# Second-layer bias of the first graph network carried inside the aggregation matmul, with the loads, clears and waits that go with it

A Trainium2 kernel in raw Bass, reviewed for correctness before it was run.

## The reference

~~~python
import numpy as np
import jax
import jax.numpy as jnp
def _softmax(x, axis=-1):
    return jax.nn.softmax(x, axis=axis)
def _gelu(x):
    return jax.nn.gelu(x, approximate=True)
def _silu(x):
    return jax.nn.silu(x)
def _sigmoid(x):
    return jax.nn.sigmoid(x)
def _layernorm(x, axis=-1, eps=1e-5):
    m = jnp.mean(x, axis=axis, keepdims=True)
    v = jnp.var(x, axis=axis, keepdims=True)
    return (x - m) / jnp.sqrt(v + eps)
def _scatter_add(tgt, idx, src, axis=0):
    return tgt.at[idx].add(src)
def _segment_sum(src, seg, n):
    return jax.ops.segment_sum(src, seg, n)
kernel_name = 'mk_adj_preln_d2_adj_256_7b9207'
def setup_inputs(seed: int = 0):
    np.random.seed(seed)
    _w = jnp.asarray
    def _rec_inputs():
        import jax
        import jax.numpy as jnp
        _gk = jax.random.key(seed)
        x = -8.015e-05 + 0.9999 * jax.random.normal(jax.random.fold_in(_gk, 1), (16, 1024, 256), jnp.float32)
        _w = (1.0 + jnp.arange(1024, dtype=jnp.float32)) ** -0.5
        _w = _w / _w.mean()
        _pij = jnp.clip(0.00390625 * _w[:, None] * _w[None, :], 0.0, 1.0)
        _a = jax.random.uniform(jax.random.fold_in(_gk, 2), (16, 1024, 1024)) < _pij
        _a = jnp.logical_or(_a, jnp.swapaxes(_a, -1, -2))
        _a = jnp.logical_or(_a, jnp.eye(1024, dtype=bool))
        _af = _a.astype(jnp.float32)
        _af = _af * jax.random.uniform(jax.random.fold_in(_gk, 3), (16, 1024, 1024), jnp.float32, 0.05, 0.999837)
        adj = _af
        return x, adj
    x, adj = _rec_inputs()
    def _L0_gnn_setup():
        import jax, jax.numpy as jnp
        import numpy as np
        GROUPS = [list(range(25)), [0, 1, 2, 3, 4, 5, 6, 7, 8], [0, 9, 10, 11, 12, 13, 14], [6, 7, 8, 12, 13, 14], [3, 4, 5, 9, 10, 11]]
        B, N, D_IN, D_HID = (8192, 25, 256, 512)
        def _graph_conv(x, adj, W, b):
            n = adj.shape[-1]
            A = adj + jnp.eye(n, dtype=adj.dtype)
            deg = jnp.sum(A, axis=-1)
            deg_safe = jnp.where(deg == 0, 1.0, deg)
            dinv = jnp.where(deg == 0, 0.0, deg_safe ** (-0.5))
            norm_adj = dinv[:, :, None] * A * dinv[:, None, :]
            support = jnp.einsum('bnd,de->bne', x, W)
            out = jnp.einsum('bnm,bme->bne', norm_adj, support) + b
            return jax.nn.relu(out)
        key = jax.random.key(seed)
        ks = jax.random.split(key, 7)
        s1 = float(np.sqrt(6.0 / (D_IN + D_HID)))
        s2 = float(np.sqrt(6.0 / (D_HID + D_IN)))
        return {'x': jax.random.normal(ks[0], (B, N, D_IN), dtype=jnp.float32), 'adj': jax.random.uniform(ks[1], (B, N, N), dtype=jnp.float32), 'W1': jax.random.uniform(ks[2], (5, D_IN, D_HID), jnp.float32, -s1, s1), 'b1': jnp.zeros((5, D_HID), dtype=jnp.float32), 'W2': jax.random.uniform(ks[3], (5, D_HID, D_IN), jnp.float32, -s2, s2), 'b2': jnp.zeros((5, D_IN), dtype=jnp.float32), 'fusion_w': jnp.ones((5,), dtype=jnp.float32)}
    _L0_gnn_all = _L0_gnn_setup()
    _L0_gnn_in = {k: v for k, v in _L0_gnn_all.items() if k in ('W1', 'b1', 'W2', 'b2', 'fusion_w', )}
    del _L0_gnn_all
    def _L1_gnn_setup():
        import jax, jax.numpy as jnp
        import numpy as np
        from jax import lax
        DIM = 256
        EPS = 1e-05
        def _bn(h, g, b, m, v):
            scale = g / jnp.sqrt(v + EPS)
            return h * scale[None, :, None] + (b - m * scale)[None, :, None]
        def _conv1d(h, w, pad):
            return lax.conv_general_dilated(h, w, window_strides=(1,), padding=[(pad, pad)], dimension_numbers=('NCH', 'OIH', 'NCH'))
        key = jax.random.key(seed)
        ks = jax.random.split(key, 16)
        bs, n, d = (16, 2048, DIM)
        s = 0.05
        return {'x': jax.random.normal(ks[0], (bs, n, d), jnp.float32), 'mask': jnp.ones((bs, n, n), jnp.float32), 'w_se': jax.random.normal(ks[1], (3, d), jnp.float32) * s, 'b_se': jnp.zeros((3,), jnp.float32), 'conv1_w': jax.random.normal(ks[2], (d, d, 1), jnp.float32) * s, 'bn1_g': jnp.ones((d,), jnp.float32), 'bn1_b': jnp.zeros((d,), jnp.float32), 'bn1_m': jnp.zeros((d,), jnp.float32), 'bn1_v': jnp.ones((d,), jnp.float32), 'conv2_w': jax.random.normal(ks[3], (d, d, 17), jnp.float32) * s, 'bn2_g': jnp.ones((d,), jnp.float32), 'bn2_b': jnp.zeros((d,), jnp.float32), 'bn2_m': jnp.zeros((d,), jnp.float32), 'bn2_v': jnp.ones((d,), jnp.float32), 'w_msg': jax.random.normal(ks[4], (d, d), jnp.float32) * s, 'b_msg': jnp.zeros((d,), jnp.float32), 'w_ih': jax.random.normal(ks[5], (3 * d, 2 * d), jnp.float32) * s, 'b_ih': jnp.zeros((3 * d,), jnp.float32), 'w_hh': jax.random.normal(ks[6], (3 * d, d), jnp.float32) * s, 'b_hh': jnp.zeros((3 * d,), jnp.float32)}
    _L1_gnn_all = _L1_gnn_setup()
    _L1_gnn_in = {k: v for k, v in _L1_gnn_all.items() if k in ('w_se', 'b_se', 'conv1_w', 'bn1_g', 'bn1_b', 'bn1_m', 'bn1_v', 'conv2_w', 'bn2_g', 'bn2_b', 'bn2_m', 'bn2_v', 'w_msg', 'b_msg', 'w_ih', 'b_ih', 'w_hh', 'b_hh', )}
    del _L1_gnn_all
    return {
        "x": x,
        "adj": adj,
        "L0_gnn_W1": _L0_gnn_in["W1"],
        "L0_gnn_b1": _L0_gnn_in["b1"],
        "L0_gnn_W2": _L0_gnn_in["W2"],
        "L0_gnn_b2": _L0_gnn_in["b2"],
        "L0_gnn_fusion_w": _L0_gnn_in["fusion_w"],
        "L1_gnn_w_se": _L1_gnn_in["w_se"],
        "L1_gnn_b_se": _L1_gnn_in["b_se"],
        "L1_gnn_conv1_w": _L1_gnn_in["conv1_w"],
        "L1_gnn_bn1_g": _L1_gnn_in["bn1_g"],
        "L1_gnn_bn1_b": _L1_gnn_in["bn1_b"],
        "L1_gnn_bn1_m": _L1_gnn_in["bn1_m"],
        "L1_gnn_bn1_v": _L1_gnn_in["bn1_v"],
        "L1_gnn_conv2_w": _L1_gnn_in["conv2_w"],
        "L1_gnn_bn2_g": _L1_gnn_in["bn2_g"],
        "L1_gnn_bn2_b": _L1_gnn_in["bn2_b"],
        "L1_gnn_bn2_m": _L1_gnn_in["bn2_m"],
        "L1_gnn_bn2_v": _L1_gnn_in["bn2_v"],
        "L1_gnn_w_msg": _L1_gnn_in["w_msg"],
        "L1_gnn_b_msg": _L1_gnn_in["b_msg"],
        "L1_gnn_w_ih": _L1_gnn_in["w_ih"],
        "L1_gnn_b_ih": _L1_gnn_in["b_ih"],
        "L1_gnn_w_hh": _L1_gnn_in["w_hh"],
        "L1_gnn_b_hh": _L1_gnn_in["b_hh"],
    }
def reference(x, adj, L0_gnn_W1, L0_gnn_b1, L0_gnn_W2, L0_gnn_b2, L0_gnn_fusion_w, L1_gnn_w_se, L1_gnn_b_se, L1_gnn_conv1_w, L1_gnn_bn1_g, L1_gnn_bn1_b, L1_gnn_bn1_m, L1_gnn_bn1_v, L1_gnn_conv2_w, L1_gnn_bn2_g, L1_gnn_bn2_b, L1_gnn_bn2_m, L1_gnn_bn2_v, L1_gnn_w_msg, L1_gnn_b_msg, L1_gnn_w_ih, L1_gnn_b_ih, L1_gnn_w_hh, L1_gnn_b_hh):
    import jax
    import jax.numpy as jnp
    def _L0_gnn_ref(x, adj, W1, b1, W2, b2, fusion_w):
        import jax, jax.numpy as jnp
        import numpy as np
        GROUPS = [list(range(25)), [0, 1, 2, 3, 4, 5, 6, 7, 8], [0, 9, 10, 11, 12, 13, 14], [6, 7, 8, 12, 13, 14], [3, 4, 5, 9, 10, 11]]
        B, N, D_IN, D_HID = (8192, 25, 256, 512)
        def _graph_conv(x, adj, W, b):
            n = adj.shape[-1]
            A = adj + jnp.eye(n, dtype=adj.dtype)
            deg = jnp.sum(A, axis=-1)
            deg_safe = jnp.where(deg == 0, 1.0, deg)
            dinv = jnp.where(deg == 0, 0.0, deg_safe ** (-0.5))
            norm_adj = dinv[:, :, None] * A * dinv[:, None, :]
            support = jnp.einsum('bnd,de->bne', x, W)
            out = jnp.einsum('bnm,bme->bne', norm_adj, support) + b
            return jax.nn.relu(out)
        norm_w = jax.nn.softmax(fusion_w)
        fused = jnp.zeros_like(x)
        for g, idx_list in enumerate(GROUPS):
            idx = jnp.asarray(idx_list)
            x_g = x[:, idx, :]
            adj_g = adj[:, idx][:, :, idx]
            h = _graph_conv(x_g, adj_g, W1[g], b1[g])
            out_g = _graph_conv(h, adj_g, W2[g], b2[g])
            fused = fused.at[:, idx, :].add(norm_w[g] * out_g)
        return fused
    def _L1_gnn_ref(x, mask, w_se, b_se, conv1_w, bn1_g, bn1_b, bn1_m, bn1_v, conv2_w, bn2_g, bn2_b, bn2_m, bn2_v, w_msg, b_msg, w_ih, b_ih, w_hh, b_hh):
        import jax, jax.numpy as jnp
        import numpy as np
        from jax import lax
        DIM = 256
        EPS = 1e-05
        def _bn(h, g, b, m, v):
            scale = g / jnp.sqrt(v + EPS)
            return h * scale[None, :, None] + (b - m * scale)[None, :, None]
        def _conv1d(h, w, pad):
            return lax.conv_general_dilated(h, w, window_strides=(1,), padding=[(pad, pad)], dimension_numbers=('NCH', 'OIH', 'NCH'))
        d = x.shape[-1]
        xc = jnp.transpose(x, (0, 2, 1))
        h = _bn(_conv1d(xc, conv1_w, 0), bn1_g, bn1_b, bn1_m, bn1_v)
        h = jax.nn.relu(h)
        h = _bn(_conv1d(h, conv2_w, 8), bn2_g, bn2_b, bn2_m, bn2_v)
        x_conv = jnp.transpose(jax.nn.relu(h + xc), (0, 2, 1))
        s = x @ w_se.T + b_se
        sq = jnp.sum(s * s, axis=-1)
        dist = sq[:, :, None] + sq[:, None, :] - 2.0 * jnp.einsum('bnd,bmd->bnm', s, s)
        A = jnp.exp(-dist) * mask
        msg = jax.nn.relu(x @ w_msg.T + b_msg)
        x_nmp = jnp.einsum('bnm,bmd->bnd', A, msg)
        x_in = jnp.concatenate([x_conv, x_nmp], axis=-1)
        gi = x_in @ w_ih.T + b_ih
        gh = x @ w_hh.T + b_hh
        gi_r, gi_z, gi_n = (gi[..., :d], gi[..., d:2 * d], gi[..., 2 * d:])
        gh_r, gh_z, gh_n = (gh[..., :d], gh[..., d:2 * d], gh[..., 2 * d:])
        r = jax.nn.sigmoid(gi_r + gh_r)
        z = jax.nn.sigmoid(gi_z + gh_z)
        nn_ = jnp.tanh(gi_n + r * gh_n)
        return (1.0 - z) * nn_ + z * x
    h = jnp.maximum(_layernorm(x, axis=-1), 0.0)
    x = x + _L0_gnn_ref(h, adj, L0_gnn_W1, L0_gnn_b1, L0_gnn_W2, L0_gnn_b2, L0_gnn_fusion_w)
    h = jnp.maximum(_layernorm(x, axis=-1), 0.0)
    x = x + _L1_gnn_ref(h, adj, L1_gnn_w_se, L1_gnn_b_se, L1_gnn_conv1_w, L1_gnn_bn1_g, L1_gnn_bn1_b, L1_gnn_bn1_m, L1_gnn_bn1_v, L1_gnn_conv2_w, L1_gnn_bn2_g, L1_gnn_bn2_b, L1_gnn_bn2_m, L1_gnn_bn2_v, L1_gnn_w_msg, L1_gnn_b_msg, L1_gnn_w_ih, L1_gnn_b_ih, L1_gnn_w_hh, L1_gnn_b_hh)
    return x
_drawn_inputs = setup_inputs
def setup_inputs(seed=0):
    import zlib
    import numpy as np
    out = dict(_drawn_inputs(seed))
    spreads = {'L0_gnn_b1': (0.0, 0.8),
     'L0_gnn_b2': (0.0, 2.0),
     'L0_gnn_fusion_w': (1.0, 0.6),
     'L1_gnn_b_se': (0.0, 2.0),
     'L1_gnn_bn1_g': (1.0, 0.2),
     'L1_gnn_bn1_b': (0.0, 0.1),
     'L1_gnn_bn1_m': (0.0, 0.1),
     'L1_gnn_bn1_v': (1.0, 0.6),
     'L1_gnn_bn2_g': (1.0, 0.2),
     'L1_gnn_bn2_b': (0.0, 0.456),
     'L1_gnn_bn2_m': (0.0, 0.372),
     'L1_gnn_bn2_v': (1.0, 0.6),
     'L1_gnn_b_msg': (0.0, 0.1),
     'L1_gnn_b_ih': (0.0, 0.287),
     'L1_gnn_b_hh': (0.0, 0.375)}
    factors = {'L0_gnn_W1': 7.016, 'L0_gnn_W2': 5.856}
    for name, (base, spread) in spreads.items():
        noise = np.random.default_rng([zlib.crc32(name.encode()), seed]).standard_normal(out[name].shape)
        drawn = base * np.exp(spread * noise) if base else spread * noise
        out[name] = jnp.asarray(drawn.astype(out[name].dtype))
    for name, factor in factors.items():
        out[name] = (out[name] * factor).astype(out[name].dtype)
    return out
~~~

## The kernel before

This version passed the check below.

Parts that the change does not touch are left out, as marked.

~~~python
from contextlib import ExitStack
import concourse.bass as bass
from concourse import mybir
F32 = mybir.dt.float32
F16 = mybir.dt.float16
BF16 = mybir.dt.bfloat16
ALU = mybir.AluOpType
ACT = mybir.ActivationFunctionType
AX = mybir.AxisListType
P = 128
HALF = 512
WSCALE = 16.0
ASCALE = 256.0
EPS = 1e-5
NODES = 25
GROUPS = [list(range(25)), list(range(9)), [0, 9, 10, 11, 12, 13, 14],
          [6, 7, 8, 12, 13, 14], [3, 4, 5, 9, 10, 11]]
RUN = [(min(g), max(g) - min(g) + 1) for g in GROUPS]
NG = len(GROUPS)
SLOT = 32
PER = P // SLOT
PAIRS = [(0, 0), (0, 1), (1, 0), (1, 1), (0, 2), (2, 0)]
def wait(engine, sem, value):
    if isinstance(value, int) and value <= 0:
        return
    engine.wait_ge(sem, value)
def build(nc, x, adj_t, adj_head, l0_w1, l0_w2, l0_b1, l0_b2, fusion_w, masks, eye_d, weights, cols_d, row_d, out):
    B, N, D = x.shape
    HID = l0_w1.shape[-1]
    C = D // P
    HC = HID // P
    T = N // P
    H = N // HALF
    Q = B // PER
    TAPS = 17
    FOUR = 4
    V = N // FOUR
    PAD = 2
    ADJ_RING = 4
    ROWS = NODES + 3
    MW = D + 3
    OFF_CONV1 = 0
    OFF_MSG = OFF_CONV1 + C * D
    OFF_IH = OFF_MSG + C * MW
    OFF_HH = OFF_IH + 2 * C * 3 * D
    OFF_E0 = OFF_HH + C * 3 * D
    OFF_TAPS = OFF_E0 + C * D
    BLOCK = 4 * D
    EE, EO, OE, OO, SE, GE, SO, GO, GT = range(9)
    PLAIN = 6
    WCHUNK = 2 * -(-OFF_TAPS // (2 * PLAIN))
    SPLITS = PLAIN + 9 * C
    EARLY = PLAIN + 4
    assert weights.shape[1] == OFF_TAPS + 4 * C * BLOCK and H == 2 and C == 2 and T == 8 and TAPS == 17
    with ExitStack() as ctx:
        def sem(name):
            return ctx.enter_context(nc.semaphore(name))
        def keep(name, shape, dt):
            return ctx.enter_context(nc.sbuf_tensor(name, shape, dt))
        w_hi = keep("w_hi", [P, OFF_TAPS + 9 * C * BLOCK], F16)
        w_lo = keep("w_lo", [P, OFF_TAPS + 9 * C * BLOCK], F16)
        eye = keep("eye", [P, P], F32)
        eye_b = keep("eye_b", [P, P], BF16)
        cols = keep("cols", [P, 28], F32)
        bn_scale = keep("bn_scale", [P, 4], F32)
        bn_psum = keep("bn_psum", [P, 4], F32)
        bn_shift = keep("bn_shift", [P, 4], F32)
        gate_b = keep("gate_b", [P, 6], F32)
        row_b = keep("row_b", [P, MW], F32)
        half_neg = keep("half_neg", [P, 4 * NG], F32)
        ps = ctx.enter_context(nc.psum_tensor("ps", [P, 8, HALF], F32))
        xrow = keep("xrow", [P, T, D], F32)
        x_in = sem("x_loaded")
        xnew = nc.dram_tensor("xnew", [B, ROWS, D], F32).ap()
        l0_first = sem("l0_adj_mask_eye_loaded")
        l0_small = sem("l0_small_loaded")
        l0_x = sem("l0_x_loaded")
        l0_w1_in = sem("l0_w1_loaded")
        l0_w2_in = [sem(f"l0_w2_loaded{g}") for g in range(NG)]
        w_in = [sem(f"w_raw_loaded{i}") for i in range(4)]
        w_summed = sem("w_summed")
        zeroed = sem("l0_zeroed")
        chain = sem("dve_chain")
        deg_ready = sem("deg_ready")
        pool_dinv = sem("pool_dinv")
        b_ready = sem("l0_b_ready")
        pe_nt = sem("pe_nt")
        nt_ready = sem("nt_ready")
        var0_ready = sem("var0_ready")
        pool_rstd0 = sem("pool_rstd0")
        h0_ready = sem("h0_ready")
        pe_agg1 = sem("pe_agg1")
        g_ready = sem("g_ready")
        pe_w1 = sem("pe_w1")
        h2_ready = sem("h2_ready")
# ... lines 96 to 118 left out
            sp.dma_start(xrow[ROWS // FOUR:P, 0:FOUR, :], x[b, ROWS:HALF, :].rearrange("(p r) d -> p r d", r=FOUR)).then_inc(x_in, 16)
            sp.dma_start(xrow[:, FOUR:2 * FOUR, :], x[b, HALF:N, :].rearrange("(p r) d -> p r d", r=FOUR)).then_inc(x_in, 16)
        with ExitStack() as l0:
            def sb(name, shape, dt=F32):
                return l0.enter_context(nc.sbuf_tensor(name, shape, dt))
            x0 = sb("x0", [P, Q, D])
            h0 = sb("h0", [P, Q, D])
            A = sb("A", [P, Q, P])
            AM = sb("AM", [P, NG, Q, P])
            NT = sb("NT", [P, NG, Q, P])
            mask = sb("mask", [P, NG, P])
            rowmask = sb("rowmask", [P, NG])
            W = sb("W", [P, NG, C * HID])
            W1 = W[:].rearrange("p g (c h) -> p g c h", c=C)
            W2 = W[:].rearrange("p g (c d) -> p g c d", c=HC)
            w_raw = sb("w_raw", [P, 4, WCHUNK])
            w_sum = h0[:].rearrange("p q d -> p (q d)")
            b1 = sb("b1", [P, NG, HC])
            b2 = sb("b2", [1, NG, D])
            ones = sb("ones", [1, P])
            fus = sb("fus", [P, NG])
            fmx = sb("fmx", [P, 1])
            fex = sb("fex", [P, NG])
            fsum = sb("fsum", [P, 2])
            rw = sb("rw", [P, NG])
            deg = sb("deg", [P, NG, Q])
            nz = sb("nz", [P, NG, Q])
            dinv = sb("dinv", [P, NG, Q])
            dm = sb("dm", [P, NG, Q])
            st0 = sb("st0", [P, Q, 6])
            mv0 = sb("mv0", [P, Q, 2])
            rs0 = sb("rs0", [P, Q])
            nm0 = sb("nm0", [P, Q])
            at = [C * B * sum(n for _, n in RUN[:g]) for g in range(NG + 1)]
            aggregated = sb("aggregated", [P, max(at[NG], 2 * Q * D)])
            gT = [aggregated[:, at[g]:at[g + 1]].rearrange("p (c n) -> p c n", c=C) for g in range(NG)]
            h2 = [sb(f"h2{g}", [P, HC, B * RUN[g][1]]) for g in range(NG)]
            s2T = sb("s2T", [P, 2, C, B, SLOT])
            S2 = AM[:].rearrange("p g q n -> p (g q n)")[:, 0:2 * Q * D].rearrange("p (s q d) -> p s q d", s=2, q=Q)
            r2 = aggregated[:, 0:2 * Q * D].rearrange("p (s q d) -> p s q d", s=2, q=Q)
            acc = sb("acc", [P, Q, D])
            def piece(i):
                if i < PLAIN:
                    lo, n = i * WCHUNK, min(WCHUNK, OFF_TAPS - i * WCHUNK)
                    return w_raw[:, i % 4, 0:n], slice(lo, lo + n)
                block = (i - PLAIN) % 9
                lo = OFF_TAPS + (i - PLAIN) * BLOCK
                held = {GE: EE, SO: OO, GO: OE}.get(block, block)
                src = w_sum if block in (SE, GT) else w_raw[:, (PLAIN + held) % 4, 0:BLOCK]
                return src, slice(lo, lo + BLOCK)
            def turn(k):
                return [("split", k, SE), ("add", k, GT), ("split", k, GE), ("split", k, SO), ("split", k, GO), ("split", k, GT)]
            LATE = {0: turn(0)[:5], 1: turn(0)[5:], 2: [("split", 1, block) for block in (EE, EO, OE, OO)],
                    3: [("add", 1, block) for block in (SE, GE, SO, GO)], 4: turn(1)[:3], NG + 1: turn(1)[3:]}
            first_late = PLAIN + 9
            LATE_HIGH = [range(EARLY, first_late), range(first_late, first_late + 4),
                         range(first_late + 4, first_late + 8), range(first_late + 8, SPLITS), ()]
            with nc.Block() as block:
                @block.sync
                def _(sp):
                    sp.dma_start(mask[:], masks[:, 0:NG * P].rearrange("p (g n) -> p g n", g=NG)).then_inc(l0_first, 16)
                    sp.dma_start(eye[:], eye_d).then_inc(l0_first, 16)
                    sp.wait_ge(zeroed, 1)
                    for j in range(PER):
                        lo = SLOT * j
                        sp.dma_start(A[lo:lo + NODES, :, lo:lo + NODES],
                                     adj_head.rearrange("(q j) n m -> j n q m", j=PER)[j]).then_inc(l0_first, 16)
                    sp.wait_ge(zeroed, 2)
                    for j in range(PER):
                        lo = SLOT * j
                        sp.dma_start(x0[lo:lo + ROWS, :, :],
                                     x[:, 0:ROWS, :].rearrange("(q j) n d -> j n q d", j=PER)[j]).then_inc(l0_x, 16)
                    sp.dma_start(rowmask[:], masks[:, NG * P:]).then_inc(l0_small, 16)
                    sp.dma_start(cols[:], cols_d).then_inc(l0_small, 16)
                    sp.dma_start(row_b[:], row_d.partition_broadcast(P)).then_inc(l0_small, 16)
                    sp.dma_start(fus[:], fusion_w.partition_broadcast(P)).then_inc(l0_small, 16)
                    sp.dma_start(b1[:], l0_b1.rearrange("p (g h) -> p g h", g=NG)).then_inc(l0_small, 16)
                    sp.dma_start(b2[:], l0_b2.rearrange("(a g) d -> a g d", a=1)).then_inc(l0_small, 16)
                    for g in range(NG):
                        sp.dma_start(W1[:, g], l0_w1[g].rearrange("(c p) h -> p c h", p=P)).then_inc(l0_w1_in, 16)
                    for i in range(PLAIN + 4 * C):
                        if i < PLAIN + 4:
                            wait(sp, w_used, i - 3)
                            lo = i * WCHUNK if i < PLAIN else OFF_TAPS + (i - PLAIN) * BLOCK
                            n = min(WCHUNK, OFF_TAPS - lo) if i < PLAIN else BLOCK
                        else:
                            block = i - PLAIN - 4
                            if block == EE:
                                sp.wait_ge(w_used, PLAIN + GE + 1)
                            elif block == OE:
                                sp.wait_ge(w_used, PLAIN + GO + 1)
                            else:
                                sp.wait_ge(w_summed, 5)
                            lo, n = OFF_TAPS + (i - PLAIN) * BLOCK, BLOCK
                        sp.dma_start(w_raw[:, i % 4, 0:n], weights[:, lo:lo + n]).then_inc(w_in[i % 4], 16)
                    load_rest(sp, 0)
                    sp.wait_ge(xnew_ready, 1)
                    for j in range(PER):
                        sp.dma_start(xnew.rearrange("(q j) n d -> j n q d", j=PER)[j],
                                     acc[SLOT * j:SLOT * j + ROWS, :, :]).then_inc(xnew_stored, 16)
                    sp.wait_ge(xnew_stored, 16 * PER)
                    load_new(sp, 0)
                @block.gpsimd
                def _(pool):
                    nc.gpsimd.memset(A[:], 0.0).then_inc(zeroed, 1)
                    nc.gpsimd.memset(x0[:], 0.0).then_inc(zeroed, 1)
                    nc.gpsimd.memset(half_neg[:], -0.5).then_inc(half_set, 1)
                    nc.gpsimd.memset(s2T[:], 0.0).then_inc(zeroed, 1)
                    nc.gpsimd.memset(ones[:], 1.0).then_inc(zeroed, 1)
                    pool.wait_ge(half_set, 1)
                    pool.wait_ge(deg_ready, 1)
                    nc.gpsimd.tensor_tensor(dinv[:].rearrange("p g q -> p (g q)"), deg[:].rearrange("p g q -> p (g q)"),
                                            half_neg[:], ALU.pow).then_inc(pool_dinv, 1)
                    pool.wait_ge(var0_ready, 1)
                    nc.gpsimd.tensor_tensor(rs0[:], rs0[:], half_neg[:, 0:Q], ALU.pow).then_inc(pool_rstd0, 1)
                    pool.wait_ge(var_bn, 1)
                    nc.gpsimd.tensor_tensor(bn_scale[:], bn_scale[:], half_neg[:, 0:4], ALU.pow).then_inc(pool_bn, 1)
                @block.vector
                def _(dve):
                    step = [0]
                    def link(ins):
                        step[0] += 1
                        ins.then_inc(chain, 1)
                        dve.wait_ge(chain, step[0])
                    dve.wait_ge(l0_first, 16 * (2 + PER))
                    link(nc.vector.tensor_tensor(A[:], A[:], eye[:].unsqueeze(1).to_broadcast([P, Q, P]), ALU.add))
                    for g in range(NG):
                        last = nc.vector.tensor_tensor(AM[:, g], A[:], mask[:, g].unsqueeze(1).to_broadcast([P, Q, P]), ALU.mult)
                    link(last)
                    link(nc.vector.tensor_reduce(deg[:], AM[:], AX.X, ALU.add))
# ... lines 249 to 251 left out
                    link(nc.vector.tensor_scalar(nz[:], nz[:], -1.0, 1.0, ALU.mult, ALU.add))
                    dve.wait_ge(l0_x, 16 * PER)
                    for q in range(Q):
                        last = nc.vector.bn_stats(st0[:, q], x0[:, q])
# ... lines 256 to 259 left out
                    nc.vector.tensor_scalar(rs0[:], mv0[:, :, 1], EPS, None, ALU.add).then_inc(var0_ready, 1)
                    dve.wait_ge(l0_small, 16 * 6)
                    nc.vector.tensor_scalar(bn_scale[:, 0:2], cols[:, 6:8], EPS, None, ALU.add)
                    nc.vector.tensor_scalar(bn_scale[:, 2:4], cols[:, 14:16], EPS, None, ALU.add).then_inc(var_bn, 1)
                    dve.wait_ge(pool_dinv, 1)
                    link(nc.vector.tensor_tensor(dinv[:], dinv[:], nz[:], ALU.mult))
                    nc.vector.tensor_tensor(dm[:], dinv[:], rowmask[:].unsqueeze(2).to_broadcast([P, NG, Q]), ALU.mult)
                    link(nc.vector.tensor_tensor(AM[:].rearrange("p g q n -> p (g q) n"), AM[:].rearrange("p g q n -> p (g q) n"),
                                                 dinv[:].rearrange("p g q -> p (g q)").unsqueeze(2).to_broadcast([P, NG * Q, P]), ALU.mult))
                    nc.vector.tensor_copy(eye_b[:], eye[:]).then_inc(b_ready, 1)
                    dve.wait_ge(pool_rstd0, 1)
# ... lines 271 to 274 left out
                    for g in range(NG):
                        dve.wait_ge(pe_nt, g + 1)
                        nc.vector.tensor_tensor(NT[:, g], ps[:, g, :].rearrange("p (q n) -> p q n", q=Q),
                                                dm[:, g].unsqueeze(2).to_broadcast([P, Q, P]), ALU.mult).then_inc(nt_ready, 1)
                    link(nc.vector.tensor_reduce(fmx[:], fus[:], AX.X, ALU.max))
                    nc.vector.tensor_scalar(fus[:], fus[:], fmx[:], None, ALU.subtract).then_inc(fus_max, 1)
# ... lines 281 to 295 left out
                    def split(i):
                        src, dst = piece(i)
                        dve.wait_ge(w_split, i + 1)
                        nc.vector.scalar_tensor_tensor(w_lo[:, dst], src, WSCALE, w_hi[:, dst],
                                                       ALU.mult, ALU.subtract).then_inc(w_used, 1)
                    def slot(block):
                        return w_raw[:, (PLAIN + block) % 4, 0:BLOCK]
                    def add(k, block):
                        n = (SE, GE, SO, GO, GT).index(block)
                        dst, one, two, used = ((w_sum, slot(EE), slot(EO), OO + 1), (slot(EE), slot(EE), slot(OO), OO + 1),
                                               (slot(OO), slot(OO), slot(OE), OO + 1), (slot(OE), slot(OE), slot(EO), OO + 1),
                                               (w_sum, w_sum, slot(OO), SE + 1))[n]
                        dve.wait_ge(w_used, PLAIN + 9 * k + used)
                        wait(dve, w_summed, 5 * k + n if block != GT else 5 * k + 4)
                        nc.vector.tensor_tensor(dst, one, two, ALU.add).then_inc(w_summed, 1)
                    for i in range(EARLY):
                        split(i)
                    dve.wait_ge(g_ready, NG * C)
                    for block in (SE, GE, SO, GO):
                        add(0, block)
                    def weights_beside(g):
                        for kind, k, block in LATE.get(g, ()):
                            if kind == "add":
                                add(k, block)
                            else:
                                split(PLAIN + 9 * k + block)
                    dve.wait_ge(zeroed, 4)
                    def slots(g):
                        lo, n = RUN[g]
                        for d in range(C):
                            i = g * C + d
                            dve.wait_ge(pe_w2, i + 1)
                            if g >= 2:
                                dve.wait_ge(pe_s2, 2 * (g - 1))
                            nc.vector.tensor_copy(s2T[:, g % 2, d, :, lo:lo + n],
                                                  ps[:, 5 + i % 3, 0:B * n].rearrange("p (b n) -> p b n", n=n)).then_inc(s2t_ready, 1)
                    def rows(g):
                        for k in range(2):
                            i = 2 * g + k
                            dve.wait_ge(pe_s2, i + 1)
                            if g >= 2:
                                dve.wait_ge(pe_agg2, 2 * (g - 1))
                            nc.vector.tensor_copy(S2[:, g % 2, 2 * k:2 * k + 2, :],
                                                  ps[:, i % 2, :].rearrange("p (q d) -> p q d", q=2)).then_inc(s2_ready, 1)
                    def fuse(g):
                        dve.wait_ge(relu2, 2 * g + 2)
                        if g == 0:
                            dve.wait_ge(h0_ready, 1)
                            nc.vector.tensor_tensor(acc[:], x0[:], r2[:, 0], ALU.add).then_inc(acc_done, 1)
                        else:
                            dve.wait_ge(acc_done, g)
                            ins = nc.vector.tensor_tensor(acc[:], acc[:], r2[:, g % 2], ALU.add)
                            ins.then_inc(xnew_ready if g == NG - 1 else acc_done, 1)
# ... lines 349 to 357 left out
                def _(act):
                    def high(i):
                        src, dst = piece(i)
                        block = (i - PLAIN) % 9
                        if i < PLAIN or block < 4:
                            item = i if i < PLAIN else PLAIN + (i - PLAIN) // 9 * 4 + block
                            act.wait_ge(w_in[item % 4], 16 * (item // 4 + 1))
                        else:
                            act.wait_ge(w_summed, (i - PLAIN) // 9 * 5 + block - 3)
                        nc.scalar.activation(w_hi[:, dst], src, ACT.Copy, scale=WSCALE).then_inc(w_split, 1)
                    act.wait_ge(fus_max, 1)
                    nc.scalar.activation(fex[:], fus[:], ACT.Exp).then_inc(fus_ready, 1)
                    for i in range(NG * C):
                        g, c = divmod(i, C)
                        act.wait_ge(pe_agg1, i + 1)
                        nc.scalar.activation(gT[g][:, c, :], ps[:, 5 + i % 3, 0:B * RUN[g][1]], ACT.Copy).then_inc(g_ready, 1)
                        if i >= NG * C - 4:
                            high(i - (NG * C - 4))
                    for i in range(NG * HC):
# ... lines 377 to 382 left out
                        if hc == HC - 1:
                            act.dma_start(W2[:, g], l0_w2[g].rearrange("(c p) d -> p c d", p=P)).then_inc(l0_w2_in[g], 16)
                    act.wait_ge(rw_ready, 1)
                    for i in range(NG * 2):
# ... lines 387 to 393 left out
                        nc.scalar.activation(r2[:, g % 2, 2 * k:2 * k + 2, :],
                                             ps[:, 2 + i % 3, :].rearrange("p (q d) -> p q d", q=2),
                                             ACT.Relu, scale=rw[:, g:g + 1]).then_inc(relu2, 1)
                @block.tensor
                def _(pe):
                    pe.wait_ge(b_ready, 1)
                    pe.wait_ge(chain, 9)
                    for g in range(NG):
                        for q in range(Q):
                            last = nc.tensor.transpose(ps[:, g, q * P:(q + 1) * P], AM[:, g, q], eye[:])
                        last.then_inc(pe_nt, 1)
                    pe.wait_ge(h0_ready, 1)
                    for i in range(NG * C):
# ... lines 407 to 410 left out
                        for q in range(Q):
                            last = nc.tensor.matmul(ps[:, 5 + i % 3, q * PER * n:(q + 1) * PER * n].rearrange("p (j n) -> p j n", n=n),
                                                    h0[:, q, c * P:(c + 1) * P],
                                                    NT[:, g, q].rearrange("p (j n) -> p j n", n=SLOT)[:, :, lo:lo + n],
                                                    start=True, stop=True)
                        last.then_inc(pe_agg1, 1)
                    pe.wait_ge(l0_w1_in, 16 * NG)
                    for i in range(NG * HC):
# ... lines 419 to 423 left out
                        for c in range(C):
                            last = nc.tensor.matmul(ps[:, i % 5, 0:n], W1[:, g, c, hc * P:(hc + 1) * P], gT[g][:, c, :],
                                                    start=(c == 0), stop=(c == C - 1))
                        last.then_inc(pe_w1, 1)
                    def second(g):
                        n = B * RUN[g][1]
                        pe.wait_ge(l0_w2_in[g], 16)
                        for d in range(C):
                            i = g * C + d
                            wait(pe, s2t_ready, i - 2)
                            for hc in range(HC):
                                last = nc.tensor.matmul(ps[:, 5 + i % 3, 0:n], W2[:, g, hc, d * P:(d + 1) * P], h2[g][:, hc, :],
                                                        start=(hc == 0), stop=(hc == HC - 1))
                            last.then_inc(pe_w2, 1)
                    def to_rows(g):
                        pe.wait_ge(s2t_ready, C * (g + 1))
                        for k in range(2):
                            i = 2 * g + k
                            wait(pe, s2_ready, i - 1)
                            for q in range(2):
                                for d in range(C):
                                    src = s2T[:, g % 2, d, (2 * k + q) * PER:(2 * k + q + 1) * PER, :].rearrange("p b n -> p (b n)")
                                    last = nc.tensor.transpose(ps[:, i % 2, q * D + d * P:q * D + (d + 1) * P], src, eye[:])
                            last.then_inc(pe_s2, 1)
                    def aggregate(g):
                        for k in range(2):
                            i = 2 * g + k
                            pe.wait_ge(s2_ready, i + 1)
                            wait(pe, relu2, i - 2)
                            for q in range(2):
                                dst = ps[:, 2 + i % 3, q * D:(q + 1) * D]
                                nc.tensor.matmul(dst, NT[:, g, 2 * k + q], S2[:, g % 2, 2 * k + q], start=True, stop=False)
                                last = nc.tensor.matmul(dst, ones[0:1, :], b2[0:1, g, :], start=False, stop=True)
                            last.then_inc(pe_agg2, 1)
                    pe.wait_ge(g_ready, NG * C)
                    pe.wait_ge(h2_ready, NG * HC)
                    pe.wait_ge(zeroed, 4)
                    for g in range(NG + 2):
                        if g < NG:
                            second(g)
                        if 1 <= g <= NG:
                            to_rows(g - 1)
                        if g >= 2:
                            aggregate(g - 2)
        def sb(name, shape, dt=F32):
            return ctx.enter_context(nc.sbuf_tensor(name, shape, dt))
        evac = sb("evac", [P, 4, HALF])
        mix = sb("mix", [P, 5, V + 1])
        shifted = sb("shifted", [P, 2, V + 1])
        h_hi = sb("h_hi", [P, 2, C, N], F16)
        h_lo = sb("h_lo", [P, 2, C, N], F16)
        X01, X23, X02, XALL, X31 = range(4, 9)
        seq_hi = sb("seq_hi", [P, C, 9, V + 2 * PAD], F16)
        seq_lo = sb("seq_lo", [P, C, 9, V + 2 * PAD], F16)
        mf = sb("mf", [P, 4, D])
# ... lines 479 to 485 left out
        RS = sb("RS", [P, T, P], BF16)
        LS = sb("LS", [P, T, P], BF16)
        RT = sb("RT", [P, N], BF16)
        LT = sb("LT", [P, N], BF16)
        E = sb("E", [P, 2, HALF])
# ... lines 491 to 574 left out
        BANK_MSG = (6, 7, 2, 3)
        BANK_OUT = (1, 0, 4, 5)
        BANK_STACK = (6, 7)
        BANK_DIST = (6, 7)
        BANK_NMP = ((4, 5), (0, 1))
        BANK_H = (6, 7, 2, 3)
        BANK_HN, BANK_R, BANK_Z, BANK_IN = (6, 7), (2, 3), (4, 5), (0, 1)
        PIECES = H * T
        PRODUCTS = {"Pe": (EE, True, 0, V), "Re": (EO, False, 2, V + 1), "Te": (SE, True, X02, V),
                    "Po": (OE, False, 1, V + 1), "Ro": (OO, False, 3, V + 1), "To": (SO, False, X31, V),
                    "Pg": (GE, True, X01, V), "Rg": (GO, False, X23, V + 1), "Tg": (GT, True, XALL, V)}
        ORDER = [(name, k) for k in range(C) for name in ("Pe", "Re", "Ro", "Po")] + \
                [(name, k) for name in ("Te", "To", "Rg", "Pg", "Tg") for k in range(C)]
        FINISH = [name for name, k in ORDER if k == C - 1]
        PLACE = [{"Pe": (p, 0), "Te": (p, V), "Re": (0, 0), "Ro": (2, 0), "Po": (4 - p, 0), "To": (0, 0),
                  "Rg": (2, 0), "Pg": (p, 0), "Tg": (p, V)} for p in (1, 3)]
        STEPS = 15
# ... lines 592 to 596 left out
        def batches(engine, body):
            body(0, 0, 0, False)
            with engine.Fori(0, B // 2 - 1) as j:
                body(2 * j + 1, 1, j, False)
                body(2 * j + 2, 0, j + 1, False)
            body(B - 1, 1, B // 2 - 1, True)
        def first(b):
            return isinstance(b, int) and b == 0
# ... lines 605 to 656 left out
        def _(pool):
            def norm(b):
                pool.wait_ge(ln_var, b + 1)
                nc.gpsimd.tensor_tensor(rstd[:], rstd[:], half_neg[:, 0:T], ALU.pow).then_inc(pool_rstd, 1)
            def body(b, p, q, last):
                for t in range(T):
                    pool.wait_ge(act_msg, T * b + t + 1)
                    nc.gpsimd.tensor_tensor(m_lo[:, t], mf[:, t % 4], m_hi[:, t], ALU.subtract).then_inc(pool_mlo, 1)
                for j in range(PIECES):
                    pool.wait_ge(act_ahi, PIECES * b + j + 1)
                    nc.gpsimd.tensor_tensor(a_lo[:, j % T], E[:, j % 2], a_hi[:, j % T], ALU.subtract).then_inc(pool_alo, 1)
                    if j == 7 and not last:
                        norm(b + 1)
# ... lines 670 to 675 left out
            for buf in (seq_hi, seq_lo, RS, LS):
                nc.gpsimd.memset(buf[:], 0.0).then_inc(pads, 1)
            batches(pool, body)
        @block.scalar
        def _(act):
# ... lines 681 to 685 left out
            def body(b, p, q, last):
# ... lines 687 to 705 left out
                for i, dst in enumerate((RT, LT)):
                    act.wait_ge(pe_stack, 2 * b + i + 1)
                    nc.scalar.activation(dst[:], ps[:, BANK_STACK[i], :].bitcast(BF16), ACT.Copy).then_inc(act_stack, 1)
                def exponential(j):
                    act.wait_ge(pe_dist, PIECES * b + j + 1)
# ... lines 711 to 776 left out
        def _(dve):
# ... lines 778 to 812 left out
            def body(b, p, q, last):
# ... lines 814 to 818 left out
                def split_sum(c):
# ... lines 820 to 834 left out
                    for n, (dst, src) in enumerate(((slice(X01, X31), slice(0, 4)), (X31, 4))):
                        lo, width = (PAD, V) if n == 0 else (PAD - 1, V + 1)
                        nc.vector.tensor_copy(seq_hi[:, c, dst, lo:lo + width], mix[:, src, 0:width]).then_inc(sum_hi_done, 1)
                    for n, (dst, src) in enumerate(((slice(X01, X31), slice(0, 4)), (X31, 4))):
                        lo, width = (PAD, V) if n == 0 else (PAD - 1, V + 1)
                        dve.wait_ge(sum_hi_done, 2 * i + n + 1)
                        nc.vector.tensor_tensor(seq_lo[:, c, dst, lo:lo + width], mix[:, src, 0:width],
                                                seq_hi[:, c, dst, lo:lo + width], ALU.subtract).then_inc(sum_done, 1)
                def message(t):
                    bank = BANK_MSG[t % 4]
# ... lines 845 to 866 left out
                LINKS = 7
# ... lines 868 to 1038 left out
        def _(pe):
# ... lines 1040 to 1070 left out
            def body(b, p, q, last):
# ... lines 1072 to 1101 left out
                def stacks():
                    pe.wait_ge(stack_done, b + 1)
                    for i, src in enumerate((RS, LS)):
                        for t in range(T):
                            ins = nc.tensor.transpose(ps[:, BANK_STACK[i], :].bitcast(BF16)[:, t * P:(t + 1) * P], src[:, t], eye_b[:])
                        ins.then_inc(pe_stack, 1)
                def distances(j):
# ... lines 1109 to 1111 left out
                    if j >= 2:
                        pe.wait_ge(act_exp, PIECES * b + j - 1)
                    nc.tensor.matmul(ps[:, BANK_DIST[j % 2], :], LT[:, t * P:(t + 1) * P], RT[:, h * HALF:(h + 1) * HALF],
                                     start=True, stop=True).then_inc(pe_dist, 1)
                def passing(j):
                    h, t = divmod(j, T)
# ... lines 1118 to 1123 left out
                    for d in range(C):
                        cut = slice(d * P, (d + 1) * P)
                        for n, (w, v) in enumerate(((m_hi, a_hi), (m_hi, a_lo), (m_lo, a_hi))):
                            ins = nc.tensor.matmul(ps[:, BANK_NMP[h][d], :], w[:, t, cut], v[:, t],
                                                   start=(t == 0 and n == 0), stop=(t == T - 1 and n == 2))
                    ins.then_inc(pe_piece, 1)
# ... lines 1130 to 1156 left out
                for m in range(C):
                    step = 0
                    for name, k in ORDER:
# ... lines 1160 to 1171 left out
                        for a, col in enumerate(taps):
                            for i, (w, v) in enumerate(((w_hi, seq_hi), (w_hi, seq_lo), (w_lo, seq_hi))):
                                ins = nc.tensor.matmul(ps[:, bank, at:at + width], w[:, col:col + P], v[:, k, s, a:a + width],
                                                       start=(k == 0 and a == 0 and i == 0),
                                                       stop=(k == C - 1 and a == len(taps) - 1 and i == 2))
# ... lines 1177 to 1233 left out
def kernel(x, adj, L0_gnn_W1, L0_gnn_b1, L0_gnn_W2, L0_gnn_b2, L0_gnn_fusion_w,
           L1_gnn_w_se, L1_gnn_b_se, L1_gnn_conv1_w, L1_gnn_bn1_g, L1_gnn_bn1_b, L1_gnn_bn1_m, L1_gnn_bn1_v,
           L1_gnn_conv2_w, L1_gnn_bn2_g, L1_gnn_bn2_b, L1_gnn_bn2_m, L1_gnn_bn2_v, L1_gnn_w_msg, L1_gnn_b_msg,
           L1_gnn_w_ih, L1_gnn_b_ih, L1_gnn_w_hh, L1_gnn_b_hh):
    import numpy as np
    import concourse.bacc as bacc
    from concourse.bass_utils import run_bass_kernel_spmd
    def chunks(w):
        w = np.asarray(w)
        return np.moveaxis(w.reshape(w.shape[0] // P, P, -1), 0, 1).reshape(P, -1)
    def columns(v):
        return np.asarray(v).reshape(-1, P).T
    masks = np.zeros((P, NG * P + NG), np.float32)
    for g, nodes in enumerate(GROUPS):
        for j in range(PER):
            masks[:, [g * P + j * SLOT + n for n in nodes]] = 1
            masks[[j * SLOT + n for n in nodes], NG * P + g] = 1
    t = np.transpose
    B, N, _ = x.shape
    arrays = {
        "x": x,
        "adj_t": t(adj.reshape(B, N // (4 * P), P, 4, N // (4 * P), P, 4), (0, 6, 4, 5, 3, 1, 2)).reshape(B, N, N),
        "adj_head": adj[:, :NODES, :NODES],
        "l0_w1": L0_gnn_W1,
        "l0_w2": L0_gnn_W2,
        "l0_b1": columns(L0_gnn_b1.reshape(-1)),
        "l0_b2": L0_gnn_b2,
        "fusion_w": L0_gnn_fusion_w,
        "masks": masks,
        "eye": np.eye(P, dtype=np.float32),
        "weights": np.concatenate([
            chunks(t(L1_gnn_conv1_w[:, :, 0])),
            chunks(np.concatenate([t(L1_gnn_w_msg), t(L1_gnn_w_se)], axis=1)),
            chunks(t(L1_gnn_w_ih)),
            chunks(t(L1_gnn_w_hh)),
            chunks(t(L1_gnn_conv2_w[:, :, 0])),
            chunks(t(L1_gnn_conv2_w[:, :, [i for lo in (4, 2, 1, 3) for i in range(lo, 17, 4)]], (1, 2, 0)))], axis=1),
        "cols": np.concatenate([columns(v) for v in (
            L1_gnn_bn1_g, L1_gnn_bn1_b, L1_gnn_bn1_m, L1_gnn_bn1_v,
            L1_gnn_bn2_g, L1_gnn_bn2_b, L1_gnn_bn2_m, L1_gnn_bn2_v, L1_gnn_b_ih, L1_gnn_b_hh)], axis=1),
        "row": np.concatenate([L1_gnn_b_msg, L1_gnn_b_se]),
    }
    arrays = {f"in_{name}": np.ascontiguousarray(a) for name, a in arrays.items()}
    nc = bacc.Bacc("TRN2", target_bir_lowering=False, num_devices=1, dynamic_dma_scratch_size=1024)
    args = [nc.dram_tensor(name, a.shape, mybir.dt.from_np(a.dtype), kind="ExternalInput").ap()
            for name, a in arrays.items()]
    out = nc.dram_tensor("out_0", x.shape, F32, kind="ExternalOutput").ap()
    build(nc, *args, out)
    ran = run_bass_kernel_spmd(nc, [arrays], core_ids=[0])
    return ran.results[0]["out_0"]
~~~

## The change

The second graph convolution added its bias with a separate one-row matmul after every aggregation matmul. The change stores the bias in an unused node slot of the feature-major support buffer `s2T`, so that the existing transpose carries it into row 31 of `S2`. It also loads a row of ones into partition 31 of `NT`. One K=128 matmul then yields aggregation plus bias, which drops twenty small matmuls, the `ones` tile and one memset.

~~~diff
--- before.py
+++ after.py
@@ -23,9 +23,9 @@
 def wait(engine, sem, value):
     if isinstance(value, int) and value <= 0:
         return
     engine.wait_ge(sem, value)
-def build(nc, x, adj_t, adj_head, l0_w1, l0_w2, l0_b1, l0_b2, fusion_w, masks, eye_d, weights, cols_d, row_d, out):
+def build(nc, x, adj_t, adj_head, l0_w1, l0_w2, l0_b1, l0_b2, fusion_w, masks, ones_row, eye_d, weights, cols_d, row_d, out):
     B, N, D = x.shape
     HID = l0_w1.shape[-1]
     C = D // P
     HC = HID // P
@@ -73,8 +73,9 @@
         x_in = sem("x_loaded")
         xnew = nc.dram_tensor("xnew", [B, ROWS, D], F32).ap()
         l0_first = sem("l0_adj_mask_eye_loaded")
         l0_small = sem("l0_small_loaded")
+        bias_row_in = sem("l0_bias_row_loaded")
         l0_x = sem("l0_x_loaded")
         l0_w1_in = sem("l0_w1_loaded")
         l0_w2_in = [sem(f"l0_w2_loaded{g}") for g in range(NG)]
         w_in = [sem(f"w_raw_loaded{i}") for i in range(4)]
@@ -133,10 +134,9 @@
             W2 = W[:].rearrange("p g (c d) -> p g c d", c=HC)
             w_raw = sb("w_raw", [P, 4, WCHUNK])
             w_sum = h0[:].rearrange("p q d -> p (q d)")
             b1 = sb("b1", [P, NG, HC])
-            b2 = sb("b2", [1, NG, D])
-            ones = sb("ones", [1, P])
+            b2 = sb("b2", [P, NG, C])
             fus = sb("fus", [P, NG])
             fmx = sb("fmx", [P, 1])
             fex = sb("fex", [P, NG])
             fsum = sb("fsum", [P, 2])
@@ -192,12 +192,15 @@
                     sp.dma_start(cols[:], cols_d).then_inc(l0_small, 16)
                     sp.dma_start(row_b[:], row_d.partition_broadcast(P)).then_inc(l0_small, 16)
                     sp.dma_start(fus[:], fusion_w.partition_broadcast(P)).then_inc(l0_small, 16)
                     sp.dma_start(b1[:], l0_b1.rearrange("p (g h) -> p g h", g=NG)).then_inc(l0_small, 16)
-                    sp.dma_start(b2[:], l0_b2.rearrange("(a g) d -> a g d", a=1)).then_inc(l0_small, 16)
+                    sp.dma_start(b2[:], l0_b2.rearrange("p (g c) -> p g c", g=NG)).then_inc(l0_small, 16)
                     for g in range(NG):
                         sp.dma_start(W1[:, g], l0_w1[g].rearrange("(c p) h -> p c h", p=P)).then_inc(l0_w1_in, 16)
                     for i in range(PLAIN + 4 * C):
+                        if i == PLAIN + 2:
+                            sp.wait_ge(pe_agg1, NG * C)
+                            sp.dma_start(NT[SLOT - 1:SLOT].rearrange("p g q n -> p (g q n)"), ones_row).then_inc(bias_row_in, 16)
                         if i < PLAIN + 4:
                             wait(sp, w_used, i - 3)
                             lo = i * WCHUNK if i < PLAIN else OFF_TAPS + (i - PLAIN) * BLOCK
                             n = min(WCHUNK, OFF_TAPS - lo) if i < PLAIN else BLOCK
@@ -223,9 +226,8 @@
                     nc.gpsimd.memset(A[:], 0.0).then_inc(zeroed, 1)
                     nc.gpsimd.memset(x0[:], 0.0).then_inc(zeroed, 1)
                     nc.gpsimd.memset(half_neg[:], -0.5).then_inc(half_set, 1)
                     nc.gpsimd.memset(s2T[:], 0.0).then_inc(zeroed, 1)
-                    nc.gpsimd.memset(ones[:], 1.0).then_inc(zeroed, 1)
                     pool.wait_ge(half_set, 1)
                     pool.wait_ge(deg_ready, 1)
                     nc.gpsimd.tensor_tensor(dinv[:].rearrange("p g q -> p (g q)"), deg[:].rearrange("p g q -> p (g q)"),
                                             half_neg[:], ALU.pow).then_inc(pool_dinv, 1)
@@ -318,16 +320,18 @@
                             if kind == "add":
                                 add(k, block)
                             else:
                                 split(PLAIN + 9 * k + block)
-                    dve.wait_ge(zeroed, 4)
+                    dve.wait_ge(zeroed, 3)
                     def slots(g):
                         lo, n = RUN[g]
                         for d in range(C):
                             i = g * C + d
                             dve.wait_ge(pe_w2, i + 1)
                             if g >= 2:
                                 dve.wait_ge(pe_s2, 2 * (g - 1))
+                            if d == 0:
+                                nc.vector.tensor_copy(s2T[:, g % 2, :, 0:B:PER, SLOT - 1], b2[:, g].unsqueeze(2).to_broadcast([P, C, Q]))
                             nc.vector.tensor_copy(s2T[:, g % 2, d, :, lo:lo + n],
                                                   ps[:, 5 + i % 3, 0:B * n].rearrange("p (b n) -> p b n", n=n)).then_inc(s2t_ready, 1)
                     def rows(g):
                         for k in range(2):
@@ -451,14 +455,14 @@
                             pe.wait_ge(s2_ready, i + 1)
                             wait(pe, relu2, i - 2)
                             for q in range(2):
                                 dst = ps[:, 2 + i % 3, q * D:(q + 1) * D]
-                                nc.tensor.matmul(dst, NT[:, g, 2 * k + q], S2[:, g % 2, 2 * k + q], start=True, stop=False)
-                                last = nc.tensor.matmul(dst, ones[0:1, :], b2[0:1, g, :], start=False, stop=True)
+                                last = nc.tensor.matmul(dst, NT[:, g, 2 * k + q], S2[:, g % 2, 2 * k + q], start=True, stop=True)
                             last.then_inc(pe_agg2, 1)
                     pe.wait_ge(g_ready, NG * C)
                     pe.wait_ge(h2_ready, NG * HC)
-                    pe.wait_ge(zeroed, 4)
+                    pe.wait_ge(zeroed, 3)
+                    pe.wait_ge(bias_row_in, 16)
                     for g in range(NG + 2):
                         if g < NG:
                             second(g)
                         if 1 <= g <= NG:
@@ -1256,11 +1260,12 @@
         "adj_head": adj[:, :NODES, :NODES],
         "l0_w1": L0_gnn_W1,
         "l0_w2": L0_gnn_W2,
         "l0_b1": columns(L0_gnn_b1.reshape(-1)),
-        "l0_b2": L0_gnn_b2,
+        "l0_b2": columns(L0_gnn_b2.reshape(-1)),
         "fusion_w": L0_gnn_fusion_w,
         "masks": masks,
+        "ones_row": np.ones((1, NG * (B // PER) * P), np.float32),
         "eye": np.eye(P, dtype=np.float32),
         "weights": np.concatenate([
             chunks(t(L1_gnn_conv1_w[:, :, 0])),
             chunks(np.concatenate([t(L1_gnn_w_msg), t(L1_gnn_w_se)], axis=1)),
~~~

## The check

The check is the build for the chip, then a run in the instruction-level simulator with its race detector on. The run must end, and the outputs must be finite and agree with the reference within bounds. The ways it can end:

A. it passes
B. a data race: two accesses to the same memory (SBUF, PSUM or DRAM) that nothing orders, a PSUM bank conflict among them
C. a semaphore race: a wait that different increments can meet, or an increment or clear that is not ordered with a wait and can change what the wait sees
D. deadlock or hang: instructions wait on each other for ever, whether the build finds the cycle, the simulator stops, or the run times out
E. NaN or inf turns up in an output or on the way
F. wrong values: finite, but they differ from the reference by more than the check allows
G. a read of memory that was never written or still holds another tile's data, or an access out of bounds
H. the build refuses the kernel: no space, an operand or instruction that the hardware rules do not allow, or a check of the builder such as low-precision accumulation
I. the chip stops the program with an error

## The review, before the run

**Algebra and layout.**
- Slots are 32 wide and nodes occupy 0 to 24, so slot 31 is free. The widest run in `RUN` is 0..24.
- The bias goes to `s2T[:, g % 2, :, 0:B:PER, SLOT - 1]`, which is batches 0, 4, 8 and 12. These are j=0 of each q, since b = q·4 + j.
- The transpose source takes four consecutive batches, so the bias lands on partition 31 of each `S2[:, g % 2, 2k+q]`.
- Partitions 63, 95 and 127 keep the memset zeros, so the bias is added once, not four times.
- `columns(L0_gnn_b2.reshape(-1))` puts `b2[g, c*128+p]` at `[p, g*2+c]`, which matches `"p (g c) -> p g c"`. Chunk d is transposed into columns d·128 onward.
- All 128 output rows receive the bias, as with the old `ones[0:1, :]`. The later `rw` scaling is unchanged.

**`NT` row 31 (least trusted place).** DVE writes all of `NT`, the first aggregation reads it, and SP then overwrites one partition by DMA.
- `sp.wait_ge(pe_agg1, NG * C)` waits for 10, and PE increments once for each of 10 trips. All first-layer reads are therefore finished.
- DVE's writes precede those reads through `nt_ready`. Its PE-side wait falls in omitted lines, but the version that passed needed it.
- The aggregation reads come after `pe.wait_ge(bias_row_in, 16)`, met by exactly one DMA of +16.
- The destination is [1, 5·4·128 = 2560] and `ones_row` is (1, 2560). A DMA starting at partition 31 is not an engine operand, and the row is contiguous.

**Deadlock.** SP reaches i = 8 after `w_used >= 4` at i = 7.
- That needs `split(3)`, hence `high(3)`, which ACT runs after its trip i = 9 has already waited `pe_agg1 >= 10`. The new SP wait is met by then.
- `high(0..3)` need only weight pieces 0 to 3, which are loaded without a positive wait.
- The ones DMA is issued before SP's next `w_used` wait. PE's new wait depends only on earlier work, so no cycle forms.

**`s2T` reuse.**
- The bias copy sits after `pe_s2 >= 2*(g-1)`, so both transposes of group g-2 have read that parity.
- For g < 2 it follows `dve.wait_ge(zeroed, 3)`.
- The copy has no increment, but the next DVE copy increments `s2t_ready`, and PE waits `C*(g+1)`. The accepted code already relies on DVE order this way: the first `bn_scale` add has no increment and the second raises `var_bn`.
- Slot 31 and `lo:lo+n` are disjoint addresses, although the strided extents interleave. Both writes are on one engine.

**Counts.**
- `zeroed` now has three increments (A, x0, s2T). The visible waits are 1, 2, 3 and 3. An omitted wait for 4 would hang, but no omitted region has a reason to hold one.
- `l0_small` still has six loads against `16 * 6`, and DVE has passed that wait before it reads `b2`.
- `s2t_ready`, `pe_agg2` and `pe_s2` totals are unchanged.

**PSUM.** Each half-bank is now a single `start=True, stop=True` matmul. The second half's start clears written-bits across the bank but leaves the data (the Trainium skill, "PSUM — Partial Sum Buffer"). The first half needs no further accumulation. `last` is the q=1 matmul, so `pe_agg2` covers both halves.

**Uninitialised reads and numerics.** The memset covers all of `s2T`, and stale nodes meet zero rows of `NT` as before. The transpose is fp32, and the bias product is still 1·b2 in fp32.

**Build.**
- `in_ones_row` sits between masks and eye in both the dictionary and the signature.
- The copy has shape [P, 2, 4] on both sides, with a stride-0 source.
- SBUF use falls by about 5.6 KB per partition. One semaphore is added.
- The stepped slice `0:B:PER` is ordinary indexing.

Chances: A 91%, B 3%, C 1%, D 1%, E 0.5%, F 1.5%, G 0.5%, H 1%, I 0.5%.

Forecast: A.

## The result

The version passed the check.

## Which parts matter

Each of these was run through the same check:

- the change without its part at lines 196 to 200 (from `sp.dma_start(b2[:], l0_b2.rearrange("(a g) d -> a g d", a=1)).then_inc`) of the kernel before: deadlocked ("DeadlockException: Deadlock detected! / simulate(): machine quiescent with 21 timeline(s) still parked — deadlock: /   core 0 I-237: parked on SemWait { wait: SyncWait { sync_type: semaphore, id: 130, ant_name: Some("pe_w2"), wait_mode: sem_ge_imm, wait_value: Some(1), wait_reg: None }, receive_overhead_ns: 7 }")

## Why

The full change passed, so the check found no unordered access among those below and the values agree within the bounds. One run with a part left out shows that the new wait depends on the new load.

**The run without the load part.** The omitted part holds both the new `b2` load and the only DMA that increments `bias_row_in`.
- In PE's code order, `pe.wait_ge(bias_row_in, 16)` stands before the loop that calls `second(g)`. The only visible increment of `pe_w2` is `last.then_inc(pe_w2, 1)` inside `second`.
- In DVE's code order, `dve.wait_ge(pe_w2, i + 1)` in `slots(g)` asks for 1 at g=0, d=0.
- PE, the holder, never reaches `second(0)`, because nothing raises `bias_row_in`. DVE, the waiter, then stays at `pe_w2` 1.
- The message fits: it prints a wait on "pe_w2" with `wait_value: Some(1)` among "21 timeline(s) still parked". It is a missing increment, not a cycle. The message does not print PE's own wait; that is read from the code.

**The ones row in `NT`.** It has three neighbours in time.
- DVE writes all of `NT`. At partition 31 those values are zero, since `dm` carries `rowmask`, whose row 31 is zero. A ones DMA landing before that write would be wiped out and the bias lost (not run).
- PE reads `NT` in ten first-layer trips. `sp.wait_ge(pe_agg1, NG * C)` puts the DMA after all ten.
- The second aggregation reads it after `bias_row_in` reaches 16, from one DMA of +16.

**SP's place in its loop.** The block runs at i = 8, after SP has seen `w_used` at 4.
- That needs `split(3)`, and so `high(3)`, which ACT issues after its own wait for `pe_agg1` 10. The new SP wait is already met.
- At i = 10 SP waits for `w_used` 12, which includes late splits. If the left-out DVE loop places those after `slots(0)`, a ones DMA behind that wait would close a cycle SP, DVE, PE, SP (not run).

**The bias slot in `s2T`.** The copy sits after `dve.wait_ge(pe_s2, 2 * (g - 1))`.
- At g=2 this asks for 2, which is both rounds (four transposes each) of group 0.
- Later DVE copies raise `s2t_ready`, and PE waits for `C*(g+1)`. The bias shares no address with `lo:lo+n`, which ends at 24 or below.

**Layout.** `columns` puts `b2[g, c*128+p]` at `[p, 2g+c]`. Chunk d is transposed to columns from d·128, and slot 31 of j=0 becomes `S2` partition 31. Row 31 of `NT` is ones over all 128 columns, so all four batches get the bias.

**PSUM.** Each half-bank is one `start=True, stop=True` matmul. By the Trainium skill, "PSUM — Partial Sum Buffer", a start clears written-bits over the bank and leaves the data, so the second half cannot damage the finished first.

**Not settled.** The run without the part stopped on the missing semaphore, so it says nothing of the old `b2` load's layout. No run drops `pe_agg1`, the `pe_s2` order or the bias copy alone.

## On a chip

The bias copy has no increment of its own, so PE relies on a later Vector copy's completion to cover it; nothing shown measures that on a chip. The Trainium skill, "VectorE: DVE Perf Modes", warns that back-to-back Vector instructions are not a visibility fence for a same-engine read-after-write, which is a different case, since here the reader is PE behind a semaphore.

## The review in hindsight

The forecast was right. The step that decided it was the deadlock count: SP at i = 8 has already seen `w_used` at 4, which implies `high(3)` and therefore `pe_agg1` at 10. With "met by exactly one DMA of +16" it also found the link whose absence stopped the run without the load part.

One reason holds and has a second guard that the review did not name: "Partitions 63, 95 and 127 keep the memset zeros, so the bias is added once, not four times." `NT` is zero on those partitions, since `dm` is multiplied by `rowmask` and the ones DMA touches only `SLOT - 1:SLOT`. The bias would be added once even if all four slots held it. Either zero keeps the count at one; the conclusion stands.

## What to carry to other kernels

When a constant is moved into a spare row of an operand that already has a producer and earlier readers, check that waits order its write after both, and that the new reader waits for it. The run without the load shows that a wait whose only increment is missing can park an engine downstream, and that the line printed from the report may name a victim such as `pe_w2` and not the missing semaphore. Before inserting a wait into a loading queue, count what the queue's earlier waits already imply, and check that the load is issued before any wait that depends on its reader.
